# A change to a kernel

A Trainium2 kernel in raw Bass. Each change is traced through the code before it is run; then its result is given, and at the end why.

## The inputs

From the reference program:

~~~python
kernel_name = 'mk_sandwich_d2_jaxref_r8_50a198'
~~~

The reference program's inputs, by name, type and shape:

~~~text
L0_attn_x: float32 [16, 256, 128]
L0_attn_Wq: float32 [128, 128]
L0_attn_Wk: float32 [128, 128]
L0_attn_Wv: float32 [128, 128]
L0_attn_Wo: float32 [128, 128]
L0_ffn_wqkv: float32 [2, 128, 1536]
L0_ffn_q_scale: float32 [2, 64]
L0_ffn_k_scale: float32 [2, 64]
L0_ffn_wo: float32 [2, 512, 128]
L0_ffn_ln_g: float32 [2, 128]
L0_ffn_ln_b: float32 [2, 128]
L0_ffn_w1: float32 [2, 128, 682]
L0_ffn_b1: float32 [2, 682]
L0_ffn_w2: float32 [2, 341, 128]
L0_ffn_b2: float32 [2, 128]
L1_attn_W_in: float32 [128, 512]
L1_attn_conv_w: float32 [256, 4]
L1_attn_conv_b: float32 [256]
L1_attn_W_x: float32 [256, 96]
L1_attn_W_dt: float32 [64, 256]
L1_attn_b_dt: float32 [256]
L1_attn_A_log: float32 [256, 16]
L1_attn_D: float32 [256]
L1_attn_W_out: float32 [256, 128]
L1_ffn_w_gate: int32 [384, 128]
L1_ffn_w_up: int32 [384, 128]
L1_ffn_w_down: int32 [128, 384]
~~~

## The kernel

This version passes the check below. Parts that the changes do not touch are left out, as marked.

~~~python
import numpy as np
from contextlib import ExitStack, contextmanager
import concourse.bass as bass
from concourse import mybir
F32 = mybir.dt.float32
I32 = mybir.dt.int32
F32R = mybir.dt.float32r
ALU = mybir.AluOpType
ACT = mybir.ActivationFunctionType
AX = mybir.AxisListType
P = 128
BATCH, SEQ, DIM = 16, 256, 128
TPB = SEQ // P
NT = BATCH * TPB
LN_EPS = 1e-5
LEN_SCALE = 2.0 ** 8
AH, ADK = 16, 8
AG = 4
DEPTH, FH, FD, WIN = 2, 8, 64, 64
INNER = FH * FD
HID = DIM * 4 * 2 // 3
HCH = [(0, 114), (114, 114), (228, 113)]
MASKED = 1e30
# ... lines 24 to 59 left out
    xpos = np.stack([c64 * sc * -8.0, s64 * sc * s2 * -8.0, c64 / sc, s64 / sc * s2], 1) * LEN_SCALE
    xpos = xpos.reshape(TPB, P, 4, FD).transpose(1, 0, 2, 3).astype(f)
    wmask = np.full((P, TPB, 192), MASKED, f)
# ... lines 63 to 71 left out
def flat(ap):
    return ap.rearrange("p a c -> p (a c)")
def build(nc, d, out, stop=99):
    ctx = ExitStack()
    names = {}
    def sb(name, shape, dt=F32):
# ... lines 78 to 88 left out
    with ctx:
        X = sb("X", [P, NT, DIM])
        Z = sb("Z", [P, NT, DIM])
        Y = sb("Y", [P, NT, DIM])
        STAT = sb("STAT", [P, NT, 6])
        RSTD = sb("RSTD", [P, NT])
        NMR = sb("NMR", [P, NT])
        EPS = sb("EPS", [P, 2])
        ident = sb("ident", [P, P])
        ps = ctx.enter_context(nc.psum_tensor("ps", [P, 8, 512], F32))
# ... lines 99 to 102 left out
        def wait_alone(e, semaphore, value):
            if e.engine not in passed:
                passed[e.engine] = nc.alloc_semaphore(name=f"passed_{len(passed)}")
            e.wait_ge(semaphore, value)
            e.sem_inc(passed[e.engine], 1)
# ... lines 108 to 176 left out
        def attention():
            with ExitStack() as c:
                def tb(name, shape, dt=F32):
                    return c.enter_context(nc.sbuf_tensor(name, shape, dt))
# ... lines 181 to 205 left out
                NPAIR, NQUAD = len(pairs), len(pairs) // 2
                SBANK, TBANK, OBANK, XBANK = 0, 2, 4, 6
                def past(e, semaphore, value):
                    if not (isinstance(value, int) and value <= 0):
                        e.wait_ge(semaphore, value)
# ... lines 211 to 220 left out
                def run(e, prepare, attend, finish):
                    both = sequences(prepare, attend, finish)
                    with e.Fori(0, BATCH // 2 - 1) as k:
                        both(2 * k + 1, 1, 2 * k, 2 * k + 2)
                        both(2 * k + 2, 0, 2 * k + 1, 2 * k + 3)
                    both(BATCH - 1, 1, BATCH - 2, None)
                    for step in range(NPAIR):
                        finish(BATCH - 1, 1, step)
                with nc.Block() as block:
# ... lines 230 to 246 left out
                                e.tensor_tensor(QK[:, n, :], rot[:, n, 0, :], rot[:, n, 1, :], ALU.add).then_inc(S["qk_ready"], 1)
# ... lines 248 to 281 left out
                        def evac(i, p):
                            if p % 2:
                                e.wait_ge(S["pT_psum"], i * NPAIR + p + 1)
                                past(e, S["pv_done"], i * NQUAD + p // 2 - 1)
                                e.activation(PT[:, p % NPT, :, :, :].rearrange("p a b c -> p (a b c)"), ps[:, TBANK + p % 2, :],
                                             ACT.Copy).then_inc(S["pT_odd"], 1)
# ... lines 288 to 306 left out
                    def _(e):
# ... lines 308 to 320 left out
                        def evac(i, p):
                            if p % 2 == 0:
                                e.wait_ge(S["pT_psum"], i * NPAIR + p + 1)
                                past(e, S["pv_done"], i * NQUAD + p // 2 - 1)
                                e.tensor_copy(PT[:, p % NPT, :, :, :].rearrange("p a b c -> p (a b c)"), ps[:, TBANK + p % 2, :])\
                                 .then_inc(S["pT_even"], 1)
# ... lines 327 to 334 left out
                                e.tensor_tensor(OT[:, :], ps[:, OBANK + u, 0:SEQ], RS[:, :], ALU.mult).then_inc(S["oT_ready"], 1)
# ... lines 336 to 340 left out
                        def attend(i, u, p, before):
                            qt, r, sp = pairs[p]
# ... lines 343 to 345 left out
                            for a in range(2):
                                h = 4 * (2 * sp + a) + r
                                e.tensor_tensor_reduce(SBS[:, p % NSB, a, :], ps[:, SBANK + p % 2, a * SEQ:(a + 1) * SEQ], dist[:, qt, :],
                                                       2.0 ** (-8.0 * h / AH), 3.0e38, ALU.add, ALU.min,
                                                       accum_out=MN[:, u, 2 * p + a:2 * p + a + 1]).then_inc(S["s_moved"], 1)
# ... lines 351 to 356 left out
                    def _(e):
# ... lines 358 to 394 left out
                        def turn(i, p):
                            if p % 2:
                                past(e, S["pT_odd"], i * NQUAD + p // 2)
                            else:
                                past(e, S["pT_even"], i * NQUAD + p // 2)
                            e.wait_ge(S["p_ready"], i * 2 * NPAIR + 2 * p + 2)
                            for a in range(2):
                                for kb in range(TPB):
                                    at = (a * TPB + kb) * P
                                    ins = e.transpose(ps[:, TBANK + p % 2, at:at + P], PR[:, p % NSB, a, kb * P:(kb + 1) * P], ident[:, :])
                            ins.then_inc(S["pT_psum"], 1)
                        def weigh(i, u, k):
# ... lines 407 to 412 left out
                            for kb in range(TPB):
                                for what in range(2):
                                    for g in range(AG):
                                        o = slice(32 * g, 32 * g + 32)
                                        at = what * SEQ + qt * P
# ... lines 418 to 422 left out
                        def finish(i, u, step):
# ... lines 424 to 427 left out
                            if step == 9:
                                e.wait_ge(S["oT_ready"], i + 1)
# ... lines 430 to 432 left out
                        def attend(i, u, p, before):
                            qt, r, sp = pairs[p]
# ... lines 435 to 438 left out
                            for a in range(2):
                                ins = e.matmul(ps[:, SBANK + p % 2, a * SEQ:(a + 1) * SEQ], QKX[rows, u, 2 * sp + a, 0, qt * P:(qt + 1) * P],
                                               QKX[rows, u, 2 * sp + a, 1, :], start=True, stop=True)
                            ins.then_inc(S["s_psum"], 1)
                            if p >= 2:
                                turn(i, p - 2)
                            if p >= 5 and p % 2:
                                weigh(i, u, (p - 5) // 2)
                            if before is not None:
                                finish(before, 1 - u, p)
                        run(e, prepare, attend, finish)
        def make_y():
            y_made = sem("y_made")
            with nc.Block() as block:
                @block.scalar
                def _(e):
                    with e.Fori(0, NT // 4) as i:
                        for t in range(4):
                            k = bass.ds(i * 4 + t, 1)
                            e.activation(flat(Y[:, k, :]), flat(X[:, k, :]), ACT.Identity, scale=RSTD[:, k],
                                         bias=NMR[:, k]).then_inc(y_made, 1)
        def window_attention(l):
            c = ExitStack()
# ... lines 462 to 493 stand in the diff
                        e.dma_start(wqkv[:, :], d["wqkv"][l]).then_inc(S["w_in"], 16)
                        e.dma_start(wo[:, :, :], d["wo"][l].rearrange("(c p) n -> p c n", p=P)).then_inc(S["w_in"], 16)
                        e.dma_start(xpos[:, :, :, :], d["xpos"]).then_inc(S["w_in"], 16)
                        e.dma_start(wmask[:, :, :], d["wmask"]).then_inc(S["w_in"], 16)
                        for n, name in enumerate(("qs", "ks")):
                            row = d[name][l:l + 1, :]
                            e.dma_start(scl[:, 2 * n, :], row.to_broadcast([P, FD])).then_inc(S["w_in"], 16)
                            for x in range(2):
                                o = (1 - x) * FD // 2
                                e.dma_start(scl[:, 2 * n + 1, x * FD // 2:(x + 1) * FD // 2],
                                            row[:, o:o + FD // 2].to_broadcast([P, FD // 2])).then_inc(S["w_in"], 16)
# ... lines 505 to 757 stand in the diff
                def tb(name, shape, dt=F32):
                    return c.enter_context(nc.sbuf_tensor(name + str(l), shape, dt))
                G, TG = 2, 2 * TPB
                NG = BATCH // G
                W1, W2 = tb("g_w1", [P, 2 * HID]), tb("g_w2", [114, 3, DIM])
                W1G = tb("g_w1g", [P, 2 * HID])
                lgb = tb("g_lgb", [P, 2])
                B1 = tb("g_b1", [114, 2, 3])
                center, mean = tb("g_center", [P, P]), tb("g_mean", [P, P])
                HN = tb("g_hn", [P, BATCH, SEQ])
                yg, hT = tb("g_yg", [P, TG, DIM]), tb("g_hT", [P, G, SEQ])
                HC, SQ, RT = tb("g_hc", [P, G * SEQ]), tb("g_sq", [P, G * SEQ]), tb("g_rt", [P, G * SEQ])
                GL, HG = tb("g_gl", [114, 3, G * SEQ]), tb("g_hg", [114, 3, G * SEQ])
                names = ("w_in zeroed w1_scaled b1_psum b1_ready yg_ready yT_psum hT_ready hc_psum hc_ready sq_ready var_psum ln_ready rt_ready "
                         "hn_ready a_psum g_psum gl_ready hg_ready o_psum y_ready").split()
                S = {n: sem(f"g{l}_{n}") for n in names}
                with nc.Block() as block:
                    @block.sync
                    def _(e):
                        e.dma_start(W1[:, :], d["w1"][l]).then_inc(S["w_in"], 16)
                        for n, (o, m) in enumerate(HCH):
                            e.dma_start(W2[0:m, n, :], d["w2b"][l, o:o + m, :]).then_inc(S["w_in"], 16)
                            for x in range(2):
                                e.dma_start(B1[0:m, x, n:n + 1], d["b1"][l, x * HID + o:x * HID + o + m].unsqueeze(1)).then_inc(S["w_in"], 16)
                        e.dma_start(W2[113:114, 2, :], d["w2b"][l, HID:HID + 1, :]).then_inc(S["w_in"], 16)
                        e.dma_start(lgb[:, 0:1], d["lg"][l].unsqueeze(1)).then_inc(S["w_in"], 16)
                        e.dma_start(lgb[:, 1:2], d["lb"][l].unsqueeze(1)).then_inc(S["w_in"], 16)
# ... lines 785 to 787 left out
                    def _(e):
                        e.memset(hT[:, :, 0:1], 0.0).then_inc(S["zeroed"], 1)
                        e.memset(mean[:, :], 1.0 / DIM).then_inc(S["zeroed"], 1)
# ... lines 791 to 810 left out
                    def _(e):
# ... lines 812 to 817 left out
                        with e.Fori(0, NG) as i:
                            e.wait_ge(S["yT_psum"], i + 1)
                            yT = ps[:, 0, :].rearrange("p (b t) -> p b t", b=G)
                            e.tensor_copy(hT[0:64, :, :], yT[0:64, :, :]).then_inc(S["hT_ready"], 1)
                            e.tensor_copy(hT[64:128, :, 1:SEQ], yT[64:128, :, 0:SEQ - 1]).then_inc(S["hT_ready"], 1)
# ... lines 823 to 837 left out
                            e.tensor_tensor(flat(Y[:, k, :]), ps[:, 6, :], flat(Y[:, k, :]), ALU.add).then_inc(S["y_ready"], 1)
# ... lines 839 to 875 left out
        def state_space():
            c = ExitStack()
            with c:
                def tb(name, shape, dt=F32):
                    return c.enter_context(nc.sbuf_tensor(name, shape, dt))
                G, TG = 2, 2 * TPB
                NG = BATCH // G
# ... lines 883 to 886 left out
                A, D = tb("m_A", [P, CH, NST]), tb("m_D", [P, CH])
# ... lines 888 to 910 left out
                                e.dma_start(tile[:, :], d[name]).then_inc(S["w_in"], 16)
# ... lines 912 to 986 left out
                NQ = 4
# ... lines 988 to 999 left out
                R = {n: sem("s_" + n) for n in names2}
# ... lines 1001 to 1125 left out
        def silu_ffn():
            c = ExitStack()
            with c:
                def tb(name, shape, dt=F32):
                    return c.enter_context(nc.sbuf_tensor(name, shape, dt))
                G, TG = 2, 2 * TPB
                NG, NCH, T = BATCH // G, HID1 // P, G * SEQ
# ... lines 1133 to 1263 left out
~~~

## The check

Each version is built for the chip and then run in the instruction-level simulator with its race detector on. The run must end, and the outputs must be finite and agree with the reference within bounds. A version can fail by a data race, a semaphore race, a deadlock, NaN or inf, wrong values, a read of memory that it has not written, or a refusal by the build. The simulator fills memory that was never written with NaN and refuses most reads of bytes that still belong to an earlier tile.

## Change 1, to the kernel above

~~~diff
--- before.py
+++ after.py
@@ -462,32 +462,53 @@
             with c:
                 def tb(name, shape, dt=F32):
                     return c.enter_context(nc.sbuf_tensor(name + str(l), shape, dt))
-                G, TG = 2, 2 * TPB
-                wqkv, wo = tb("w_qkv", [P, 3 * INNER]), tb("w_wo", [P, INNER // P, DIM])
+                NC = INNER // P
+                wqkv, wo = tb("w_qkv", [P, 3 * INNER]), tb("w_wo", [P, NC, DIM])
                 xpos, wmask = tb("w_xpos", [P, TPB, 4, FD]), tb("w_mask", [P, TPB, 192])
                 scl = tb("w_scl", [P, 4, FD])
-                yg, hT = tb("w_yg", [P, TG, DIM]), tb("w_hT", [P, G, SEQ])
-                SQ = tb("w_sq", [P, 2, 2 * INNER])
-                SS, RN = tb("w_ss", [P, TG, 2 * FH]), tb("w_rn", [P, TG, 2 * FH])
-                QK = tb("w_qk", [P, 2, 2 * INNER])
-                RC, RSN = tb("w_rc", [P, 2, 2 * INNER]), tb("w_rs", [P, 2, 2 * INNER])
-                V = tb("w_v", [P, TG, INNER])
-                QKT = tb("w_qkT", [P, 2, INNER // P, G * SEQ])
-                NSB, NPT = 3, 4
-                SBS, PR = tb("w_scores", [P, NSB, 2, 192]), tb("w_probs", [P, NSB, 2, SEQ])
-                PT = tb("w_probsT", [P, NPT, 2, TPB, P])
-                MN, SM = tb("w_min", [P, 32]), tb("w_sum", [P, TG, FH])
-                RI, ON, OT = tb("w_ri", [P, TG, FH]), tb("w_on", [P, INNER]), tb("w_oT", [P, INNER // P, P])
-                names = ("w_in zeroed tables yg_ready yT_psum hT_ready qkv_psum sq_ready ss_ready rn_ready ln_ready v_ready qk_ready "
-                         "rs_ready rc_ready r_ready rT_psum rT_ready s_psum s_moved p_ready pT_psum pT_even pT_odd pv_done "
-                         "ri_ready on_ready oT_psum oT_ready o_psum y_ready").split()
+                yg, hT = tb("w_yg", [P, 2, DIM]), tb("w_hT", [P, SEQ + 1])
+                SQ = tb("w_sq", [P, 2 * INNER])
+                SS, RN = tb("w_ss", [P, 2, 2 * FH]), tb("w_rn", [P, 2, 2 * FH])
+                QK = tb("w_qk", [P, 2 * INNER])
+                RC, RSN = tb("w_rc", [P, 2 * INNER]), tb("w_rs", [P, 2, 2 * INNER])
+                V = tb("w_v", [P, 4, INNER])
+                QT, KT = tb("w_qT", [P, 2, NC, P]), tb("w_kT", [P, 2, NC, SEQ])
+                SBS, PR = tb("w_scores", [P, 4, 2, 192]), tb("w_probs", [P, 4, 2, SEQ])
+                PT = tb("w_probsT", [P, 4, 2, TPB, P])
+                MN, SM = tb("w_min", [P, 4, 4, 2]), tb("w_sum", [P, 4, 4, 2])
+                OT = tb("w_oT", [P, 2, NC, P])
+                names = ("w_in zeroed tables yg_ready yT_psum hT_ready qk_psum v_psum sq_ready sum_ready ss_ready ln_ready rn_ready "
+                         "v_ready qk_ready rs_ready rc_ready r_ready rT_psum rT_ready s_psum s_moved p_ready ri_ready n_ready pT_psum "
+                         "pT_even pT_odd pv_done oT_ready o_psum y_ready").split()
                 S = {n: sem(f"w{l}_{n}") for n in names}
-                NG = BATCH // G
-                pairs = [(b, t, bp, a) for b in range(G) for t in range(TPB) for bp in range(2) for a in range(2)]
-                NPAIR = len(pairs)
                 KEYS = [P, 192]
-                def heads(p):
-                    return [2 * (2 * pairs[p][2] + x) + pairs[p][3] for x in range(2)]
+                SBANK, TBANK, OBANK, QBANK, YBANK, VBANK = 0, 2, 4, 5, 6, 7
+                STEPS = 4
+                def heads(s):
+                    return [4 * (s // 2) + 2 * x + s % 2 for x in range(2)]
+                def past(e, semaphore, value, alone=False):
+                    if not (isinstance(value, int) and value <= 0):
+                        (wait_alone if alone else lambda e, s, v: e.wait_ge(s, v))(e, semaphore, value)
+                def run(e, step):
+                    def steps(T, m):
+                        for s in range(STEPS):
+                            def pair(lag, f):
+                                back, sp = divmod(s - lag, STEPS)
+                                if not isinstance(T, int) or 0 <= T + back < NT:
+                                    f(T + back, (m + back) % 4, sp)
+                            def prep(at, f):
+                                if (s - at) % STEPS == 0:
+                                    ahead = 2 + (s - at) // STEPS
+                                    if not isinstance(T, int) or 0 <= T + ahead < NT:
+                                        f(T + ahead, (m + ahead) % 4)
+                            step(pair, prep)
+                    for T in range(-3, 2):
+                        steps(T, T % 4)
+                    with e.Fori(0, (NT - 4) // 4) as k:
+                        for j in range(4):
+                            steps(4 * k + 2 + j, (2 + j) % 4)
+                    for T in range(NT - 2, NT + 3):
+                        steps(T, T % 4)
                 with nc.Block() as block:
                     @block.sync
                     def _(e):
@@ -505,253 +526,251 @@
                         e.wait_ge(S["w_in"], 160)
                     @block.gpsimd
                     def _(e):
-                        e.memset(hT[:, :, 0:1], 0.0).then_inc(S["zeroed"], 1)
+                        e.memset(hT[:, 0:1], 0.0).then_inc(S["zeroed"], 1)
                         e.memset(PR[:, :, :, :], 0.0).then_inc(S["zeroed"], 1)
                         e.wait_ge(S["w_in"], 160)
                         for t in range(TPB):
                             e.tensor_tensor(xpos[:, t, :, :], xpos[:, t, :, :], scl[:, :, :], ALU.mult).then_inc(S["tables"], 1)
                         e.wait_ge(S["tables"], TPB)
-                        with e.Fori(0, NG) as i:
-                            for t in range(TG):
-                                u = t % 2
-                                for n in range(2):
-                                    e.wait_ge(S["qk_ready"], i * 2 * TG + 2 * t + n + 1)
-                                    if t >= 2:
-                                        e.wait_ge(S["r_ready"], i * TG + t - 1)
-                                    src = QK[:, u, n * INNER:(n + 1) * INNER].rearrange("p (h x c) -> p h x c", h=FH, x=2)
-                                    dst = RSN[:, u, n * INNER:(n + 1) * INNER].rearrange("p (h x c) -> p h x c", h=FH, x=2)
-                                    tab = xpos[:, t % TPB, 2 * n + 1, :].rearrange("p (x c) -> p x c", x=2)
-                                    for x in range(2):
-                                        e.tensor_tensor(dst[:, :, x, :], src[:, :, 1 - x, :],
-                                                        tab[:, x, :].unsqueeze(1).to_broadcast([P, FH, FD // 2]), ALU.mult)\
-                                         .then_inc(S["rs_ready"], 1)
+                        def sines(T, m):
+                            past(e, S["rT_psum"], 2 * (T - 1))
+                            for n in range(2):
+                                e.wait_ge(S["qk_ready"], 2 * T + n + 1)
+                                src = QK[:, n * INNER:(n + 1) * INNER].rearrange("p (h x c) -> p h x c", h=FH, x=2)
+                                dst = RSN[:, m % 2, n * INNER:(n + 1) * INNER].rearrange("p (h x c) -> p h x c", h=FH, x=2)
+                                tab = xpos[:, m % TPB, 2 * n + 1, :].rearrange("p (x c) -> p x c", x=2)
+                                for x in range(2):
+                                    e.tensor_tensor(dst[:, :, x, :], src[:, :, 1 - x, :],
+                                                    tab[:, x, :].unsqueeze(1).to_broadcast([P, FH, FD // 2]), ALU.mult)\
+                                     .then_inc(S["rs_ready"], 1)
+                        def divide(T, m, s):
+                            t = m % TPB
+                            n, to = KEYS[t], 0 if t == 0 else WIN
+                            wait_alone(e, S["ri_ready"], T * STEPS + s + 1)
+                            for x in range(2):
+                                pr = PR[:, s, x, to:to + n]
+                                e.tensor_scalar(pr, pr, SM[:, m, s, x:x + 1], 1.0, ALU.mult, ALU.mult).then_inc(S["n_ready"], 1)
+                        def step(pair, prep):
+                            pair(1, divide)
+                            prep(4, sines)
+                        run(e, step)
                     @block.scalar
                     def _(e):
                         e.preload_act_table_set("natural_log_exp_and_others")
                         e.wait_ge(S["zeroed"], 2)
-                        with e.Fori(0, NG) as i:
-                            wait_alone(e, S["y_ready"], i * TG)
-                            e.activation(yg[:, :, :], Y[:, bass.ds(i * TG, TG), :], ACT.Copy).then_inc(S["yg_ready"], 1)
-                            def squares(t):
-                                u = t % 2
-                                for n in range(2):
-                                    e.wait_ge(S["qkv_psum"], i * 3 * TG + 3 * t + n + 1)
-                                    if t >= 2:
-                                        e.wait_ge(S["ss_ready"], i * TG + t - 1)
-                                    e.activation(SQ[:, u, n * INNER:(n + 1) * INNER], ps[:, 1 + 3 * u + n, :], ACT.Square)\
-                                     .then_inc(S["sq_ready"], 1)
-                                e.wait_ge(S["qkv_psum"], i * 3 * TG + 3 * t + 3)
-                                e.activation(V[:, t, :], ps[:, 3 + 3 * u, :], ACT.Copy).then_inc(S["v_ready"], 1)
-                                e.wait_ge(S["ss_ready"], i * TG + t + 1)
-                                e.activation(RN[:, t, :], SS[:, t, :], ACT.Ln, scale=LEN_SCALE ** 2).then_inc(S["ln_ready"], 1)
-                                e.wait_ge(S["ln_ready"], i * TG + t + 1)
-                                e.activation(RN[:, t, :], RN[:, t, :], ACT.Exp, scale=-0.5).then_inc(S["rn_ready"], 1)
-                            def rotated(t):
-                                for n in range(2):
-                                    e.wait_ge(S["rT_psum"], i * 2 * TG + 2 * t + n + 1)
-                                    e.activation(QKT[:, n, :, t * P:(t + 1) * P], ps[:, 7 * n, :].rearrange("p (c q) -> p c q", q=P),
-                                                 ACT.Copy).then_inc(S["rT_ready"], 1)
-                            for t in range(TG + 1):
-                                if t < TG:
-                                    squares(t)
-                                if t >= 1:
-                                    rotated(t - 1)
-                            def evac(p):
-                                if p % 2 == 1:
-                                    b, t, bp, a = pairs[p]
-                                    e.wait_ge(S["pT_psum"], i * NPAIR + p + 1)
-                                    if p >= NPT:
-                                        e.wait_ge(S["pv_done"], i * NPAIR + p - NPT + 1)
-                                    e.activation(PT[:, p % NPT, :, 0:t + 1, :], ps[:, 3 + p % 3, 0:2 * (t + 1) * P]
-                                                 .rearrange("p (a k q) -> p a k q", a=2, q=P), ACT.Copy).then_inc(S["pT_odd"], 1)
-                            def out_copy(k):
-                                e.wait_ge(S["oT_psum"], i * TG + k + 1)
-                                e.activation(OT[:, :, :], ps[:, 7, :].rearrange("p (c q) -> p c q", q=P), ACT.Copy)\
+                        def stream(T, m):
+                            past(e, S["yT_psum"], T - 1, alone=True)
+                            e.activation(yg[:, m % 2, :], flat(Y[:, bass.ds(T, 1), :]), ACT.Copy).then_inc(S["yg_ready"], 1)
+                        def squares(T, m):
+                            past(e, S["ss_ready"], T)
+                            for n in range(2):
+                                e.wait_ge(S["qk_psum"], 2 * T + n + 1)
+                                e.activation(SQ[:, n * INNER:(n + 1) * INNER], ps[:, QBANK + n, :], ACT.Square).then_inc(S["sq_ready"], 1)
+                        def roots(T, m):
+                            rn = RN[:, m % 2, :]
+                            e.wait_ge(S["ss_ready"], T + 1)
+                            e.activation(rn, SS[:, m % 2, :], ACT.Ln, scale=LEN_SCALE ** 2).then_inc(S["ln_ready"], 1)
+                            e.wait_ge(S["ln_ready"], T + 1)
+                            e.activation(rn, rn, ACT.Exp, scale=-0.5).then_inc(S["rn_ready"], 1)
+                        def values(T, m):
+                            e.wait_ge(S["v_psum"], T + 1)
+                            e.activation(V[:, m, :], ps[:, VBANK, :], ACT.Copy).then_inc(S["v_ready"], 1)
+                        def queries(T, m):
+                            e.wait_ge(S["rT_psum"], 2 * T + 1)
+                            e.activation(QT[:, m % 2, :, :], ps[:, VBANK, :].rearrange("p (c q) -> p c q", q=P), ACT.Copy)\
+                             .then_inc(S["rT_ready"], 1)
+                        def keys(T, m):
+                            e.wait_ge(S["rT_psum"], 2 * T + 2)
+                            e.activation(KT[:, m // 2, :, m % 2 * P:(m % 2 + 1) * P], ps[:, VBANK, :].rearrange("p (c q) -> p c q", q=P),
+                                         ACT.Copy).then_inc(S["rT_ready"], 1)
+                        def exps(T, m, s):
+                            t = m % TPB
+                            n, to = KEYS[t], 0 if t == 0 else WIN
+                            past(e, S["pT_psum"], T * STEPS + s - 3)
+                            for x in range(2):
+                                e.wait_ge(S["s_moved"], (T * STEPS + s) * 2 + x + 1)
+                                e.activation(PR[:, s, x, to:to + n], SBS[:, s, x, 0:n], ACT.Exp, scale=-1.0,
+                                             bias=MN[:, m, s, x:x + 1], accum_out=SM[:, m, s, x:x + 1]).then_inc(S["p_ready"], 1)
+                        def evac(T, m, s):
+                            if s % 2 == 1:
+                                t = m % TPB
+                                e.wait_ge(S["pT_psum"], T * STEPS + s + 1)
+                                past(e, S["pv_done"], (T - 1) * 2 + s // 2 + 1)
+                                e.activation(PT[:, s, :, 0:t + 1, :], ps[:, TBANK + 1, 0:2 * (t + 1) * P]
+                                             .rearrange("p (a k q) -> p a k q", a=2, q=P), ACT.Copy).then_inc(S["pT_odd"], 1)
+                        def out_copy(T, m, s):
+                            if s % 2 == 1:
+                                b = s // 2
+                                past(e, S["o_psum"], T - 1)
+                                e.wait_ge(S["pv_done"], 2 * T + b + 1)
+                                e.activation(OT[:, m % 2, 2 * b:2 * b + 2, :],
+                                             ps[:, OBANK, 2 * b * P:(2 * b + 2) * P].rearrange("p (c q) -> p c q", q=P), ACT.Copy)\
                                  .then_inc(S["oT_ready"], 1)
-                            for p in range(NPAIR + 2):
-                                if p < NPAIR:
-                                    b, t, bp, a = pairs[p]
-                                    if p >= NSB:
-                                        e.wait_ge(S["pT_psum"], i * NPAIR + p - NSB + 1)
-                                    for x, h in enumerate(heads(p)):
-                                        e.wait_ge(S["s_moved"], i * 2 * NPAIR + 2 * p + x + 1)
-                                        n, to = KEYS[t], 0 if t == 0 else WIN
-                                        e.activation(PR[:, p % NSB, x, to:to + n], SBS[:, p % NSB, x, 0:n], ACT.Exp, scale=-1.0,
-                                                     bias=MN[:, 2 * p + x:2 * p + x + 1],
-                                                     accum_out=SM[:, b * TPB + t, h:h + 1]).then_inc(S["p_ready"], 1)
-                                if p >= 2:
-                                    evac(p - 2)
-                                if p >= 6 and p % 4 == 2:
-                                    out_copy((p - 6) // 4)
-                            out_copy(TG - 1)
+                        def step(pair, prep):
+                            prep(0, stream)
+                            prep(3, roots)
+                            pair(0, exps)
+                            prep(5, values)
+                            pair(2, evac)
+                            prep(2, squares)
+                            prep(6, queries)
+                            prep(7, keys)
+                            pair(3, out_copy)
+                        run(e, step)
                     @block.vector
                     def _(e):
                         e.wait_ge(S["tables"], TPB)
                         e.wait_ge(S["zeroed"], 2)
-                        with e.Fori(0, NG) as i:
-                            e.wait_ge(S["yT_psum"], i + 1)
-                            yT = ps[:, 0, :].rearrange("p (b t) -> p b t", b=G)
-                            e.tensor_copy(hT[0:64, :, :], yT[0:64, :, :]).then_inc(S["hT_ready"], 1)
-                            e.tensor_copy(hT[64:128, :, 1:SEQ], yT[64:128, :, 0:SEQ - 1]).then_inc(S["hT_ready"], 1)
-                            def lengths(t):
-                                u = t % 2
-                                e.wait_ge(S["sq_ready"], i * 2 * TG + 2 * t + 2)
-                                e.tensor_reduce(SS[:, t, :], SQ[:, u, :].rearrange("p (h c) -> p h c", c=FD), AX.X, ALU.add)\
-                                 .then_inc(S["ri_ready"], 1)
-                                e.wait_ge(S["ri_ready"], i * (2 * TG) + t + 1)
-                                e.tensor_scalar(SS[:, t, :], SS[:, t, :], 1e-24, None, ALU.max).then_inc(S["ss_ready"], 1)
-                            def rotate(t):
-                                u = t % 2
-                                e.wait_ge(S["rn_ready"], i * TG + t + 1)
-                                if t >= 2:
-                                    e.wait_ge(S["rs_ready"], i * 4 * TG + 4 * (t - 1))
-                                for n in range(2):
-                                    e.tensor_tensor(QK[:, u, n * INNER:(n + 1) * INNER].rearrange("p (h c) -> p h c", c=FD),
-                                                    ps[:, 1 + 3 * u + n, :].rearrange("p (h c) -> p h c", c=FD),
-                                                    RN[:, t, n * FH:(n + 1) * FH].unsqueeze(2).to_broadcast([P, FH, FD]), ALU.mult)\
-                                     .then_inc(S["qk_ready"], 1)
-                                e.wait_ge(S["qk_ready"], i * 2 * TG + 2 * t + 2)
-                                for n in range(2):
-                                    e.tensor_tensor(RC[:, u, n * INNER:(n + 1) * INNER].rearrange("p (h c) -> p h c", c=FD),
-                                                    QK[:, u, n * INNER:(n + 1) * INNER].rearrange("p (h c) -> p h c", c=FD),
-                                                    xpos[:, t % TPB, 2 * n, :].unsqueeze(1).to_broadcast([P, FH, FD]), ALU.mult)\
-                                     .then_inc(S["rc_ready"], 1)
-                                e.wait_ge(S["rc_ready"], i * 2 * TG + 2 * t + 2)
-                                e.wait_ge(S["rs_ready"], i * 4 * TG + 4 * t + 4)
-                                if t >= 2:
-                                    e.wait_ge(S["rT_psum"], i * 2 * TG + 2 * (t - 1))
-                                e.tensor_tensor(RSN[:, u, :], RC[:, u, :], RSN[:, u, :], ALU.add).then_inc(S["r_ready"], 1)
-                            for t in range(TG):
-                                lengths(t)
-                                rotate(t)
-                            def evac(p):
-                                if p % 2 == 0:
-                                    b, t, bp, a = pairs[p]
-                                    e.wait_ge(S["pT_psum"], i * NPAIR + p + 1)
-                                    if p >= NPT:
-                                        e.wait_ge(S["pv_done"], i * NPAIR + p - NPT + 1)
-                                    e.tensor_copy(PT[:, p % NPT, :, 0:t + 1, :], ps[:, 3 + p % 3, 0:2 * (t + 1) * P]
-                                                  .rearrange("p (a k q) -> p a k q", a=2, q=P)).then_inc(S["pT_even"], 1)
-                            def divide(k):
-                                e.wait_ge(S["p_ready"], i * 2 * NPAIR + 8 * k + 8)
-                                e.reciprocal(RI[:, k, :], SM[:, k, :]).then_inc(S["ri_ready"], 1)
-                                e.wait_ge(S["ri_ready"], i * 2 * TG + TG + k + 1)
-                                e.wait_ge(S["pv_done"], i * NPAIR + 4 * k + 4)
-                                e.tensor_tensor(ON[:, :].rearrange("p (h c) -> p h c", c=FD),
-                                                ps[:, 6, :].rearrange("p (h c) -> p h c", c=FD),
-                                                RI[:, k, :].unsqueeze(2).to_broadcast([P, FH, FD]), ALU.mult).then_inc(S["on_ready"], 1)
-                            def residual(k):
-                                e.wait_ge(S["o_psum"], i * TG + k + 1)
-                                r = bass.ds(i * TG + k, 1)
-                                e.tensor_tensor(flat(Y[:, r, :]), ps[:, 6, 0:P], flat(Y[:, r, :]), ALU.add).then_inc(S["y_ready"], 1)
-                            for p in range(NPAIR + 2):
-                                if p < NPAIR:
-                                    b, t, bp, a = pairs[p]
-                                    wait_alone(e, S["s_psum"], i * NPAIR + p + 1)
-                                    n = KEYS[t]
-                                    if p >= NSB:
-                                        wait_alone(e, S["p_ready"], i * 2 * NPAIR + 2 * (p - NSB) + 2)
-                                    for x in range(2):
-                                        e.tensor_tensor_reduce(SBS[:, p % NSB, x, 0:n], ps[:, p % 3, x * 192:x * 192 + n], wmask[:, t, 0:n],
-                                                               1.0, 3.0e38, ALU.add, ALU.min,
-                                                               accum_out=MN[:, 2 * p + x:2 * p + x + 1]).then_inc(S["s_moved"], 1)
-                                if p >= 2:
-                                    evac(p - 2)
-                                if p >= 6 and p % 4 == 2:
-                                    divide((p - 6) // 4)
-                                    residual((p - 6) // 4)
-                            divide(TG - 1)
-                            residual(TG - 1)
+                        def shift(T, m):
+                            t, yT = m % TPB, ps[:, YBANK, 0:P]
+                            past(e, S["v_psum"], T)
+                            e.wait_ge(S["yT_psum"], T + 1)
+                            e.tensor_copy(hT[0:64, t * P:(t + 1) * P], yT[0:64, :]).then_inc(S["hT_ready"], 1)
+                            e.tensor_copy(hT[64:128, t * P + 1:(t + 1) * P + 1], yT[64:128, :]).then_inc(S["hT_ready"], 1)
+                        def lengths(T, m):
+                            ss = SS[:, m % 2, :]
+                            e.wait_ge(S["sq_ready"], 2 * T + 2)
+                            e.tensor_reduce(ss, SQ[:, :].rearrange("p (h c) -> p h c", c=FD), AX.X, ALU.add).then_inc(S["sum_ready"], 1)
+                            e.wait_ge(S["sum_ready"], T + 1)
+                            e.tensor_scalar(ss, ss, 1e-24, None, ALU.max).then_inc(S["ss_ready"], 1)
+                        def norm(T, m):
+                            e.wait_ge(S["rn_ready"], T + 1)
+                            past(e, S["rs_ready"], 4 * T)
+                            for n in range(2):
+                                e.tensor_tensor(QK[:, n * INNER:(n + 1) * INNER].rearrange("p (h c) -> p h c", c=FD),
+                                                ps[:, QBANK + n, :].rearrange("p (h c) -> p h c", c=FD),
+                                                RN[:, m % 2, n * FH:(n + 1) * FH].unsqueeze(2).to_broadcast([P, FH, FD]), ALU.mult)\
+                                 .then_inc(S["qk_ready"], 1)
+                        def cosines(T, m):
+                            for n in range(2):
+                                e.wait_ge(S["qk_ready"], 2 * T + n + 1)
+                                e.tensor_tensor(RC[:, n * INNER:(n + 1) * INNER].rearrange("p (h c) -> p h c", c=FD),
+                                                QK[:, n * INNER:(n + 1) * INNER].rearrange("p (h c) -> p h c", c=FD),
+                                                xpos[:, m % TPB, 2 * n, :].unsqueeze(1).to_broadcast([P, FH, FD]), ALU.mult)\
+                                 .then_inc(S["rc_ready"], 1)
+                        def rotate(T, m):
+                            e.wait_ge(S["rc_ready"], 2 * T + 2)
+                            e.wait_ge(S["rs_ready"], 4 * T + 4)
+                            e.tensor_tensor(RSN[:, m % 2, :], RC[:, :], RSN[:, m % 2, :], ALU.add).then_inc(S["r_ready"], 1)
+                        def move(T, m, s):
+                            t = m % TPB
+                            n = KEYS[t]
+                            past(e, S["p_ready"], (T - 1) * STEPS * 2 + 2 * s + 2)
+                            wait_alone(e, S["s_psum"], T * STEPS + s + 1)
+                            for x in range(2):
+                                e.tensor_tensor_reduce(SBS[:, s, x, 0:n], ps[:, SBANK + s % 2, x * 192:x * 192 + n], wmask[:, t, 0:n],
+                                                       1.0, 3.0e38, ALU.add, ALU.min, accum_out=MN[:, m, s, x:x + 1])\
+                                 .then_inc(S["s_moved"], 1)
+                        def invert(T, m, s):
+                            e.wait_ge(S["p_ready"], (T * STEPS + s) * 2 + 2)
+                            e.reciprocal(SM[:, m, s, :], SM[:, m, s, :]).then_inc(S["ri_ready"], 1)
+                        def evac(T, m, s):
+                            if s % 2 == 0:
+                                t = m % TPB
+                                e.wait_ge(S["pT_psum"], T * STEPS + s + 1)
+                                past(e, S["pv_done"], (T - 1) * 2 + s // 2 + 1)
+                                e.tensor_copy(PT[:, s, :, 0:t + 1, :], ps[:, TBANK, 0:2 * (t + 1) * P]
+                                              .rearrange("p (a k q) -> p a k q", a=2, q=P)).then_inc(S["pT_even"], 1)
+                        def residual(T, m, s):
+                            if s == STEPS - 1:
+                                e.wait_ge(S["o_psum"], T + 1)
+                                r = bass.ds(T, 1)
+                                e.tensor_tensor(flat(Y[:, r, :]), ps[:, OBANK, 0:P], flat(Y[:, r, :]), ALU.add).then_inc(S["y_ready"], 1)
+                        def step(pair, prep):
+                            prep(3, lengths)
+                            pair(0, move)
+                            prep(1, shift)
+                            pair(1, invert)
+                            pair(2, evac)
+                            prep(3, norm)
+                            prep(4, cosines)
+                            prep(5, rotate)
+                            pair(4, residual)
+                        run(e, step)
                     @block.tensor
                     def _(e):
                         e.wait_ge(S["w_in"], 160)
-                        with e.Fori(0, NG) as i:
-                            e.wait_ge(S["yg_ready"], i + 1)
-                            for t in range(TG):
-                                ins = e.transpose(ps[:, 0, t * P:(t + 1) * P], yg[:, t, :], ident[:, :])
-                            ins.then_inc(S["yT_psum"], 1)
-                            e.wait_ge(S["hT_ready"], i * 2 + 2)
-                            hf = hT[:, :, :].rearrange("p b t -> p (b t)")
-                            def project(t):
-                                u = t % 2
-                                if t >= 2:
-                                    e.wait_ge(S["qk_ready"], i * 2 * TG + 2 * (t - 1))
-                                    e.wait_ge(S["v_ready"], i * TG + t - 1)
-                                for n in range(3):
-                                    e.matmul(ps[:, 1 + 3 * u + n, :], hf[:, t * P:(t + 1) * P], wqkv[:, n * INNER:(n + 1) * INNER],
-                                             start=True, stop=True).then_inc(S["qkv_psum"], 1)
-                            def turn_qk(t):
-                                u = t % 2
-                                e.wait_ge(S["r_ready"], i * TG + t + 1)
-                                for n in range(2):
-                                    if t >= 1:
-                                        e.wait_ge(S["rT_ready"], i * 2 * TG + 2 * (t - 1) + n + 1)
-                                    for c4 in range(4):
-                                        ins = e.transpose(ps[:, 7 * n, c4 * P:(c4 + 1) * P],
-                                                          RSN[:, u, n * INNER + c4 * P:n * INNER + (c4 + 1) * P], ident[:, :])
-                                    ins.then_inc(S["rT_psum"], 1)
-                            project(0)
-                            for t in range(TG):
-                                if t + 1 < TG:
-                                    project(t + 1)
-                                turn_qk(t)
-                            e.wait_ge(S["rT_ready"], i * 2 * TG + 2 * TG)
-                            e.wait_ge(S["qk_ready"], i * 2 * TG + 2 * TG)
-                            e.wait_ge(S["v_ready"], i * TG + TG)
-                            def scores(p):
-                                b, t, bp, a = pairs[p]
-                                if p >= 3:
-                                    e.wait_ge(S["s_moved"], i * 2 * NPAIR + 2 * (p - 3) + 2)
-                                r = slice(64 * a, 64 * a + 64)
-                                at, n = b * SEQ + t * P, KEYS[t]
-                                k0 = b * SEQ + (0 if t == 0 else t * P - WIN)
-                                for x in range(2):
-                                    ins = e.matmul(ps[:, p % 3, x * 192:x * 192 + n], QKT[r, 0, 2 * bp + x, at:at + P],
-                                                   QKT[r, 1, 2 * bp + x, k0:k0 + n], start=True, stop=True)
-                                ins.then_inc(S["s_psum"], 1)
-                            def taken(p):
-                                e.wait_ge(S["pT_odd"] if p % 2 else S["pT_even"], i * (NPAIR // 2) + p // 2 + 1)
-                            def turn(p):
-                                b, t, bp, a = pairs[p]
-                                if p >= 3:
-                                    taken(p - 3)
-                                e.wait_ge(S["p_ready"], i * 2 * NPAIR + 2 * p + 2)
-                                for x in range(2):
-                                    for kb in range(t + 1):
-                                        at = (x * (t + 1) + kb) * P
-                                        ins = e.transpose(ps[:, 3 + p % 3, at:at + P], PR[:, p % NSB, x, kb * P:(kb + 1) * P], ident[:, :])
-                                ins.then_inc(S["pT_psum"], 1)
-                            def weigh(p):
-                                b, t, bp, a = pairs[p]
-                                if p % 4 == 0 and p:
-                                    e.wait_ge(S["y_ready"], i * TG + p // 4)
-                                taken(p)
-                                for x, h in enumerate(heads(p)):
-                                    for kb in range(t + 1):
-                                        r = slice(0 if kb == t else WIN, P)
-                                        ins = e.matmul(ps[:, 6, h * FD:(h + 1) * FD], PT[r, p % NPT, x, kb, :],
-                                                       V[r, b * TPB + kb, h * FD:(h + 1) * FD], start=(kb == 0), stop=(kb == t))
-                                ins.then_inc(S["pv_done"], 1)
-                            def out_turn(k):
-                                e.wait_ge(S["on_ready"], i * TG + k + 1)
-                                for c4 in range(4):
-                                    ins = e.transpose(ps[:, 7, c4 * P:(c4 + 1) * P], ON[:, c4 * P:(c4 + 1) * P], ident[:, :])
-                                ins.then_inc(S["oT_psum"], 1)
-                            def out_project(k):
-                                e.wait_ge(S["oT_ready"], i * TG + k + 1)
-                                for c4 in range(4):
-                                    ins = e.matmul(ps[:, 6, 0:P], OT[:, c4, :], wo[:, c4, :], start=(c4 == 0), stop=(c4 == 3))
+                        def turn_stream(T, m):
+                            e.wait_ge(S["yg_ready"], T + 1)
+                            past(e, S["qk_ready"], 2 * T)
+                            e.transpose(ps[:, YBANK, 0:P], yg[:, m % 2, :], ident[:, :]).then_inc(S["yT_psum"], 1)
+                        def project(T, m, n):
+                            at = m % TPB * P
+                            return e.matmul(ps[:, QBANK + n, :], hT[:, at:at + P], wqkv[:, n * INNER:(n + 1) * INNER], start=True, stop=True)
+                        def project_qk(T, m):
+                            e.wait_ge(S["hT_ready"], 2 * T + 2)
+                            for n in range(2):
+                                project(T, m, n).then_inc(S["qk_psum"], 1)
+                        def project_v(T, m):
+                            past(e, S["rT_ready"], 2 * T)
+                            project(T, m, 2).then_inc(S["v_psum"], 1)
+                        def turn_rotated(T, m, n):
+                            e.wait_ge(S["r_ready"], T + 1)
+                            if n == 0:
+                                e.wait_ge(S["v_ready"], T + 1)
+                            else:
+                                e.wait_ge(S["rT_ready"], 2 * T + 1)
+                            for c4 in range(NC):
+                                ins = e.transpose(ps[:, VBANK, c4 * P:(c4 + 1) * P],
+                                                  RSN[:, m % 2, n * INNER + c4 * P:n * INNER + (c4 + 1) * P], ident[:, :])
+                            ins.then_inc(S["rT_psum"], 1)
+                        def scores(T, m, s):
+                            t, a = m % TPB, s % 2
+                            if s == 0:
+                                e.wait_ge(S["rT_ready"], 2 * T + 2)
+                            past(e, S["s_moved"], (T * STEPS + s - 1) * 2)
+                            r, n, k0 = slice(64 * a, 64 * a + 64), KEYS[t], 0 if t == 0 else t * P - WIN
+                            for x in range(2):
+                                ins = e.matmul(ps[:, SBANK + s % 2, x * 192:x * 192 + n], QT[r, m % 2, 2 * (s // 2) + x, :],
+                                               KT[r, m // 2, 2 * (s // 2) + x, k0:k0 + n], start=True, stop=True)
+                            ins.then_inc(S["s_psum"], 1)
+                        def taken(T, s):
+                            past(e, S["pT_odd"] if s % 2 else S["pT_even"], 2 * T + s // 2 + 1)
+                        def turn(T, m, s):
+                            t = m % TPB
+                            taken(T + (s - 2) // STEPS, (s - 2) % STEPS)
+                            e.wait_ge(S["n_ready"], (T * STEPS + s) * 2 + 2)
+                            for x in range(2):
+                                for kb in range(t + 1):
+                                    at = (x * (t + 1) + kb) * P
+                                    ins = e.transpose(ps[:, TBANK + s % 2, at:at + P], PR[:, s, x, kb * P:(kb + 1) * P], ident[:, :])
+                            ins.then_inc(S["pT_psum"], 1)
+                        def weigh(T, m, s):
+                            if s % 2 == 0:
+                                return
+                            t, b = m % TPB, s // 2
+                            if b == 0:
+                                past(e, S["y_ready"], T)
+                            else:
+                                e.wait_ge(S["oT_ready"], 2 * T + 1)
+                            taken(T, s - 1)
+                            taken(T, s)
+                            for x in range(2):
+                                for kb in reversed(range(t + 1)):
+                                    r = slice(0 if kb == t else WIN, P)
+                                    for a in range(2):
+                                        h = heads(2 * b + a)[x]
+                                        ins = e.matmul(ps[64 * a:64 * a + 64, OBANK, (2 * b + x) * P:(2 * b + x + 1) * P],
+                                                       V[r, (m - t + kb) % 4, h * FD:(h + 1) * FD], PT[r, 2 * b + a, x, kb, :],
+                                                       start=(kb == t), stop=(kb == 0))
+                            ins.then_inc(S["pv_done"], 1)
+                        def out_project(T, m, s):
+                            if s == STEPS - 1:
+                                e.wait_ge(S["oT_ready"], 2 * T + 2)
+                                for c4 in range(NC):
+                                    ins = e.matmul(ps[:, OBANK, 0:P], OT[:, m % 2, c4, :], wo[:, c4, :], start=(c4 == 0), stop=(c4 == NC - 1))
                                 ins.then_inc(S["o_psum"], 1)
-                            for p in range(NPAIR + 3):
-                                if p < NPAIR:
-                                    scores(p)
-                                if 2 <= p < NPAIR + 2:
-                                    turn(p - 2)
-                                if p >= 3:
-                                    weigh(p - 3)
-                                    if p % 4 == 2:
-                                        out_turn((p - 6) // 4)
-                                        out_project((p - 6) // 4)
+                        def step(pair, prep):
+                            pair(0, scores)
+                            prep(1, project_qk)
+                            prep(4, project_v)
+                            pair(2, turn)
+                            pair(3, weigh)
+                            prep(0, turn_stream)
+                            prep(6, lambda T, m: turn_rotated(T, m, 0))
+                            prep(7, lambda T, m: turn_rotated(T, m, 1))
+                            pair(4, out_project)
+                        run(e, step)
         def gelu_ffn(l):
             c = ExitStack()
             with c:
~~~

### Trace

1. Hunks.
- Hunk 1: `window_attention` buffers reshaped (`hT` [128,257], `V` 4 slots, `QT`/`KT` 2 slots, `SBS`/`PR`/`PT` 4 slots, `MN`/`SM` [P,4,4,2], `OT` 2 slots). New semaphores. Banks: S 0-1, T 2-3, O 4, Q 5-7, Y 6, V 7. New scheduler `run`.
- Hunk 2: all four compute engines rewritten as `pair`/`prep` steps. GpSimd now divides `PR`, and `weigh` writes its output transposed into bank 4.

2. Schedule. Let g = 4T+s be the global step. `pair(lag, f)` at step g handles pair g−lag. `prep(at, f)` fires when s ≡ at mod 4, with ahead = 2+(s−at)//4. For at=0..3 that is tile T+2 at s=at. For at=4..7 it is tile T+1 at s=at−4. Tile U therefore gets stage `at` at g = 4(U−2)+at, and its pairs start at g=4U. The loop covers T=2..29 (7 trips of 4), with m=(2+j)%4=T%4. Preps reach tile 31 and pairs reach back to T−1, all in range. The prologue and epilogue guard integer T.

3. Deadlock among prep stages? With a relative to 4(U−2):
- a0: scalar `stream`, PE `turn_stream`, which waits `qk_ready` 2U (norm of U−1, at a=−1).
- a1: vector `shift` waits `v_psum` U, made by `project_v(U−1)` at a0. PE `project_qk` waits `hT_ready`. `shift` follows `move`, which needs `scores`, and `scores` comes first on PE.
- a3: vector `lengths`, scalar `roots`, vector `norm`. `roots` precedes `exps`, and `lengths` precedes `move`, so the chain is consistent.
- a4: `project_v(U)` waits `rT_ready` 2U, from `keys(U−1)` at a3.
- a6 and a7: `turn_rotated` precedes `queries`/`keys`, and PE has nothing earlier in those steps that depends on them.
No cycle is found.

4. Deadlock among pair stages? `turn(g−2)` waits `n_ready` from `divide`, done at step g−1. GpSimd `sines` at s=0 waits `rT_psum` 2(U−1), tile U−2, long done. `weigh(s=1)` at g=4T+4 needs `pT_odd` 2T+1 (evac at 4T+3) and `y_ready` T. `residual(T−1)` runs at 4(T−1)+7 = 4T+3, which is earlier. `weigh(s=3)` at 4T+6 needs `oT_ready` 2T+1, from `out_copy` at 4T+4. `out_project` at 4T+7 needs 2T+2, from 4T+6. `evac` waits `pv_done` (T−1)*2+s//2+1: for s=0 that is weigh(T−1, b0) at 4T, before 4T+2. Every wait points to earlier work.

5. Banks 5 and 6. Does `project_qk(U)` overwrite bank 5 before `norm(U−1)` reads it? `turn_stream` waited `qk_ready` 2U earlier on PE, and norm follows squares through `rn_ready`. Bank 6 holds yT, and `hT_ready` 2U+2 closes that overwrite. Scalar `squares` and vector `norm` are separated by `sq_ready`, `ss_ready` and `rn_ready`.

6. Bank 7. The order is `project_v` (after `rT_ready` 2U), `values`, the q transposes (after `v_ready`), `queries`, the k transposes (after `rT_ready` 2U+1), `keys`. Each hand-over has a wait.

7. `hT`. For t=0 the lower half writes columns 0:128 and the upper half 1:129, with column 0 from the memset. For t=1 the projection reads 128:256, and upper column 128 comes from the t=0 shift of the same batch. The t=1 shift writes 129:257. `past(v_psum, T)` guards the overwrite, and `project_qk` precedes `project_v` on PE, where the Trainium skill, "PSUM — Partial Sum Buffer", says matmuls complete in program order. All read bytes are written.

8. `QK`, `RC`, `RSN`, `SQ`. `norm(U)` waits `rs_ready` 4U. `cosines(U−1)` is known complete, since `rotate(U−1)` waited `rc_ready`. `cosines(U)` rewrites `RC` after `rotate(U−1)` read it on the same engine. `rn_ready` U+1 comes from scalar, which by then had run `queries(U−1)` (a=2) after `rT_psum`, itself after `r_ready`. `sines` is guarded by `rT_psum`. `squares` waits `ss_ready` U.

9. `QT`, `KT`, `V`. `queries(U)` at g=4U−2 overwrites the slot of U−2, whose last scores are at 4U−5, before the transposes on PE. `keys(U)` at 4U−1 writes slot m//2, last read by tile U−3 at the latest. `values(U)` at 4U−3 overwrites slot U−4, read by weigh(U−3, b1) at 4U−6, before `project_v` at 4U−4 on PE.

10. Score banks. `scores(g)` waits `s_moved` 2(g−1), so both moves of pair g−2 have finished. `move` waits `p_ready` for pair g−4. Rows `r` alternate with s%2, as do the banks, so each row tile has its own bank.

11. `PR`. t=0 writes 0:128 and t=1 writes 64:256. The t=1 transposes read 0:64 stale but finite, and `weigh` drops those rows with `slice(WIN, P)`. `exps(g)` waits `pT_psum` g−3. `divide` is ordered through `ri_ready` after `p_ready`. The sign follows the old code: `exp(-SBS + MN)`.

12. `weigh` layout. The output is [features, queries]. `heads(2b+a)[x]` = 4b+2x+a, so column chunk 2b+x holds head 2(2b+x)+a on partitions 64a, which matches `wo` chunk c4. For t=1 the order is kb=1: a=0 start, a=1 start, then kb=0 accumulates. The two groups sit in different quadrants, which the Trainium skill, "PSUM — Partial Sum Buffer", calls independent. The x=1 start clears bits only after x=0 has finished. The values are right.

13. Row tiles in bank 4. The same skill page warns that two TensorE writes from different row tiles of one tiling mode into one bank × quadrant collide. For t=1, kb=1 uses rows 0:128 and kb=0 uses rows 64:128. Between the two writes into partitions 0:64 sits only the a=1 matmul. All 64-row matmuls use the same row tile, 64:128, and the 128-row ones span the whole array, overlapping it. No two disjoint row tiles meet in the bank. This stays a small risk.

14. Bank 4 across engines. `out_copy(b0)` waits `pv_done` 2T+1, and `weigh(b1)` waits `oT_ready` 2T+1. `out_project` waits 2T+2, `residual` waits `o_psum`, and the next `weigh` waits `y_ready`. `OT[m%2]` is guarded by `o_psum` T−1. Banks 2 and 3 are each read by one engine, and `turn` waits `taken` for pair g−2.

15. Remaining buffers. `stream(U)` reads `Y[U]` before `residual(U)`, ordered by the chain from `yg_ready`. `yg` is guarded by `yT_psum` T−1. `SM[m]` is reused 16 pairs later, after `exps` has waited on a `turn` that followed `n_ready`. `SS`/`RN` slots are reused two tiles later, behind `sq_ready` and `ss_ready`.

16. Semaphore counts. Each semaphore except `w_in` has one incrementing engine. Waits on GpSimd's `n_ready` and `rs_ready` are at full counts, with the next increments partly ungated: `n_ready` for pair g+1 can be issued while PE waits for 2g+2. A wait on a partial count, such as `qk_ready` 2T+1 in `sines`, depends on in-order vector completion. How the detector treats GpSimd order, and back-to-back waits without `wait_alone` inside `Fori` (`rotate`, `weigh`), is not shown in the printed lines.

17. Operands. GpSimd touches SBUF only. Vector operations take at most one PSUM input each. Matmul outputs are at most 512 columns, and space shrinks or stays close to before.

18. Weighing. No certain fault was found. The riskiest new access is bank 4, shared by `weigh`, `out_copy`, `out_project` and `residual`. For the writes of `weigh` it is closed by `e.wait_ge(S["oT_ready"], 2 * T + 1)` and `past(e, S["y_ready"], T)`. The possible failures, in order, are a detector complaint on row tiles or same-engine order, then a build refusal over loop registers. The forecast is a pass.

Verdict before the run: it passes the check (chance of passing: 66 in 100).

### Result

The version passed the check.

## Why change 1 passed

A near version failed with a data race:

~~~text
PsumBankConflict: PSUM bank conflict (core 0): DVE READ(ps) and the earlier PE WRITE(ps) both use PSUM bank 0, partitions 0-31, and nothing orders them: the earlier instruction is PE instruction #4019 and engine DVE is only synchronized with PE instructions through #4017.
Prior Instruction I-5359 :  PE Matmult wait:S[w0_hT_ready]>=4 out=[dt.float32@ps_set+384:[[4096, 128], [1, 128]]] in=[dt.float32@ident_set:[[128, 128], [1, 128]], dt.float32@w_yg0_set:[[256, 128], [1, 128]]] start_tensor_calc=True stop_tensor_calc=True is_transpose=True tile_size=(128, 128) tile_position=(0, 0)  update:S[w0_yT_psum]++1
[cut]
~~~

From that version to this one (the hunks that bear on the fault; 5 others are left out):

~~~diff
--- before.py
+++ after.py
@@ -483,6 +483,5 @@
                 S = {n: sem(f"w{l}_{n}") for n in names}
                 KEYS = [P, 192]
-                SBANK, TBANK, OBANK, QBANK, VBANK = 0, 2, 4, 5, 7
-                SPARE = slice(2 * 192, 512)
+                SBANK, TBANK, OBANK, QBANK, YBANK, VBANK = 0, 2, 4, 5, 6, 7
                 STEPS = 4
                 def heads(s):
@@ -624,5 +623,5 @@
                         e.wait_ge(S["zeroed"], 2)
                         def shift(T, m):
-                            t, yT = m % TPB, ps[:, SBANK, SPARE]
+                            t, yT = m % TPB, ps[:, YBANK, 0:P]
                             past(e, S["v_psum"], T)
                             e.wait_ge(S["yT_psum"], T + 1)
@@ -694,6 +693,6 @@
                         def turn_stream(T, m):
                             e.wait_ge(S["yg_ready"], T + 1)
-                            past(e, S["hT_ready"], 2 * T)
-                            e.transpose(ps[:, SBANK, SPARE], yg[:, m % 2, :], ident[:, :]).then_inc(S["yT_psum"], 1)
+                            past(e, S["qk_ready"], 2 * T)
+                            e.transpose(ps[:, YBANK, 0:P], yg[:, m % 2, :], ident[:, :]).then_inc(S["yT_psum"], 1)
                         def project(T, m, n):
                             at = m % TPB * P
@@ -701,5 +700,4 @@
                         def project_qk(T, m):
                             e.wait_ge(S["hT_ready"], 2 * T + 2)
-                            past(e, S["qk_ready"], 2 * T)
                             for n in range(2):
                                 project(T, m, n).then_inc(S["qk_psum"], 1)
~~~

The tightest spot is the PSUM home of the stream transpose. `YBANK` 6 is also `QBANK + 1`, so TensorE writes it twice per tile while ScalarE and VectorE read it. Two waits order TensorE's overwrites. `past(e, S["qk_ready"], 2 * T)` in `turn_stream` holds the transpose until `norm` of tile T−1 has read the bank, and `norm` follows `squares` through `rn_ready`. `e.wait_ge(S["hT_ready"], 2 * T + 2)` holds the projection until `shift` has read it.

The near version wrote `ps[:, SBANK, SPARE]`, columns 384:512 of score bank 0, behind `yg_ready` and `hT_ready`, neither of which follows that step's `move`. I-5359 is that transpose: offset 384, input `w_yg0`, and `hT_ready>=4` means tile 2, in the step of the first scores. The message does not name the reader. It is likely `move`, which reads bank 0 below column 384 after `s_psum`, so through #4017, with `project_v` likely between it and #4019.

The rule comes from the Trainium skill, "PSUM — Partial Sum Buffer": two engines in one bank × quadrant collide even on disjoint columns, with an error and wrong data. The message agrees, naming bank 0, partitions 0-31. In the passing version only `scores` writes bank 0, behind `s_moved`. A run on the chip: not run.

The trace in hindsight. Step 5 decided it: it closed bank 6 with the `qk_ready` and `hT_ready` waits, though step 18 ranked bank 4 riskier.

Step 9 is false on `KT`: "slot m//2, last read by tile U−3 at the latest". For odd U, tile U−1 reads that slot at steps 4U−4 to 4U−1. It reads columns 0:128 while `keys` writes 128:256, so disjoint SBUF bytes make it safe.

Step 16 rested on unprinted detector and builder behaviour, and step 17 formed no space sum. The pass settles both for the check. The row-tile doubt of step 13 raised no complaint in the simulator and stays open for the chip.

To carry over. When a change reassigns PSUM banks or fills a bank's spare columns, list every engine that touches each bank × quadrant and find a wait or an all-engine barrier between the accesses of each two different engines, in both directions. Disjoint columns of one bank × quadrant give no protection.
